# A change to a kernel

A Trainium2 kernel in Tile for eight cores. Each change is traced through the code before it is run; then its result is given, and at the end why.

## The inputs

From the reference program:

~~~python
kernel_name = 'mk_prb_d1_jaxref_r2_d10c29'
_drawn_inputs = setup_float32
def setup_float32(seed: int=0):
    np.random.seed(seed)
    _w = jnp.asarray
    def _L0_attn_setup():
        import jax, jax.numpy as jnp
        import numpy as np
        B, S, D, H = (4, 1024, 512, 16)
        HD = D // H
        key = jax.random.key(0)
        ks = jax.random.split(key, 5)
        s = 1.0 / np.sqrt(D)
        return {'x': jax.random.normal(ks[0], (B, S, D), dtype=jnp.float32), 'W_attn': jax.random.normal(ks[1], (D, 3 * D), dtype=jnp.float32) * s, 'b_attn': jnp.zeros((3 * D,), dtype=jnp.float32), 'W_proj': jax.random.normal(ks[2], (D, D), dtype=jnp.float32) * s, 'b_proj': jnp.zeros((D,), dtype=jnp.float32)}
    _L0_attn_in = _L0_attn_setup()
    def _L0_ffn_setup():
        import jax, jax.numpy as jnp
        import numpy as np
        BLOCK = 16
        _GRID = jnp.array([0.0, 0.5, 1.0, 1.5, 2.0, 3.0, 4.0, 6.0], dtype=jnp.float32)
        _MID = jnp.array([0.25, 0.75, 1.25, 1.75, 2.5, 3.5, 5.0], dtype=jnp.float32)
        def fp4_quant_dequant(x):
            shape = x.shape
            xb = x.reshape(shape[:-1] + (shape[-1] // BLOCK, BLOCK))
            scale = jnp.max(jnp.abs(xb), axis=-1, keepdims=True) / 6.0
            scale = jnp.maximum(scale, jnp.float32(1e-12))
            xn = xb / scale
            idx = jnp.searchsorted(_MID, jnp.abs(xn))
            q = _GRID[idx] * jnp.sign(xn) * scale
            return q.reshape(shape)
        def fp4_linear(x, w):
            xq = fp4_quant_dequant(x)
            wq = fp4_quant_dequant(w)
            return jnp.einsum('bsk,nk->bsn', xq, wq)
        key = jax.random.key(0)
        k1, k2, k3, k4 = jax.random.split(key, 4)
        H, I = (512, 1408)
        x = jax.random.normal(k1, (4, 2048, H), dtype=jnp.float32)
        w_gate = jax.random.normal(k2, (I, H), dtype=jnp.float32) * 0.02
        w_up = jax.random.normal(k3, (I, H), dtype=jnp.float32) * 0.02
        w_down = jax.random.normal(k4, (H, I), dtype=jnp.float32) * 0.02
        return {'x': x, 'w_gate': w_gate, 'w_up': w_up, 'w_down': w_down}
    _L0_ffn_in = _L0_ffn_setup()
    _d = {'L0_attn_x': _L0_attn_in['x'], 'L0_attn_W_attn': _L0_attn_in['W_attn'], 'L0_attn_b_attn': _L0_attn_in['b_attn'], 'L0_attn_W_proj': _L0_attn_in['W_proj'], 'L0_attn_b_proj': _L0_attn_in['b_proj'], 'L0_ffn_w_gate': _L0_ffn_in['w_gate'], 'L0_ffn_w_up': _L0_ffn_in['w_up'], 'L0_ffn_w_down': _L0_ffn_in['w_down']}
    _x0 = _d['L0_attn_x']
    _d['L0_attn_x'] = jax.random.normal(jax.random.fold_in(jax.random.key(0), 1), (8, 1024, 512), dtype=_x0.dtype)
    del _x0
    return _d
def setup_float32(seed=0):
    import zlib
    import numpy as np
    out = dict(_drawn_inputs(seed))
    spreads = {'L0_attn_b_attn': (0.0, 0.1), 'L0_attn_b_proj': (0.0, 0.1)}
    factors = {}
    for name, (base, spread) in spreads.items():
        noise = np.random.default_rng([zlib.crc32(name.encode()), seed]).standard_normal(out[name].shape)
        drawn = base * np.exp(spread * noise) if base else spread * noise
        out[name] = jnp.asarray(drawn.astype(out[name].dtype))
    for name, factor in factors.items():
        out[name] = (out[name] * factor).astype(out[name].dtype)
    return out
def setup_inputs():
    return {k: jnp.asarray(v).astype(jnp.bfloat16) for k, v in setup_float32(0).items()}
~~~

## The kernel

This version passes the check below.

~~~python
from contextlib import ExitStack
import concourse.bass as bass
from concourse import mybir
from concourse.libnrt import PhysicalAddress, get_dma_mask_from_physical, logical_to_physical_core_id
from concourse.masks import make_identity
BF = mybir.dt.bfloat16
F = mybir.dt.float32
F16 = mybir.dt.float16
I16 = mybir.dt.int16
I32 = mybir.dt.int32
A = mybir.AluOpType
ACT = mybir.ActivationFunctionType
X = mybir.AxisListType.X
S, D, H, HD, I = 1024, 512, 16, 32, 1408
NT = S // 128
SCALE = HD ** -0.5
SAFE = 110000.0
LIFT = 2.0**14
BITS9 = 1.5 * 2.0**32
RG = [list(range(8))]
def input_shard_spec():
    mesh = ("core_a", "core_b", "hbm")
    return {
        "L0_attn_x": (mesh, None, None),
        "L0_ffn_w_gate": (mesh, None),
        "L0_ffn_w_up": (mesh, None),
        "L0_ffn_w_down": (mesh, None),
    }
def quant_chain(nc, pool, src, dst, G, B, tag, floor=1e-12, off=False):
    N = G * 16 * B
    def v4(t, n=16):
        return t[:, : G * n * B].rearrange("p (g e b) -> p g e b", g=G, b=B)
    t0 = pool.tile([128, N], BF, name=f"q0{tag}")
    t1 = pool.tile([128, N], F16, name=f"q1{tag}")
    t2 = pool.tile([128, N], F16, name=f"q2{tag}")
    mm = pool.tile([128, N // 2], BF, name=f"q3{tag}")
    sc = pool.tile([128, G * B], BF, name=f"q4{tag}")
    rf = pool.tile([128, G * B], BF, name=f"q5{tag}")
    a = v4(t0)
    nc.vector.tensor_scalar(t0[:].bitcast(I16), src.bitcast(I16), 0x7FFF, None, op0=A.bitwise_and)
    yield
    m = v4(mm, 8)
    nc.vector.tensor_tensor(m, a[:, :, 0:8, :], a[:, :, 8:16, :], op=A.max)
    yield
    nc.vector.tensor_tensor(m[:, :, 0:4, :], m[:, :, 0:4, :], m[:, :, 4:8, :], op=A.max)
    nc.vector.tensor_tensor(m[:, :, 0:2, :], m[:, :, 0:2, :], m[:, :, 2:4, :], op=A.max)
    yield
    nc.vector.tensor_tensor(m[:, :, 0:1, :], m[:, :, 0:1, :], m[:, :, 1:2, :], op=A.max)
    s3 = sc[:].rearrange("p (g b) -> p g b", g=G)
    nc.vector.tensor_scalar(s3, m[:, :, 0, :], LIFT / 6.0, LIFT * floor, op0=A.mult, op1=A.max)
    with nc.allow_low_precision(reason="block scale reciprocal, rounded to bf16"):
        nc.vector.reciprocal(rf[:], sc[:])
    yield
    sb = s3[:, :, None, :].to_broadcast([128, G, 16, B])
    rb = rf[:].rearrange("p (g b) -> p g b", g=G)[:, :, None, :].to_broadcast([128, G, 16, B])
    srcv = src.rearrange("p (g e b) -> p g e b", g=G, b=B)
    nc.vector.tensor_tensor(v4(t1), srcv, rb, op=A.mult)
    yield
    nc.vector.tensor_scalar(t2[:].bitcast(I16), t1[:].bitcast(I16), BITS9, BITS9, op0=A.add, op1=A.subtract)
    yield
    eng = nc.gpsimd if off else nc.vector
    eng.tensor_tensor(dst.rearrange("p (g e b) -> p g e b", g=G, b=B), v4(t2), sb, op=A.mult)
    yield
def drain(gen):
    for _ in gen:
        pass
def kernel(tc, ins, outs):
    body(tc, ins, outs, force_slow=False)
def body(tc, ins, outs, force_slow):
    nc = tc.nc
    out = outs[0]
    x = ins["L0_attn_x"]
    es = ExitStack()
    with es:
        sb = es.enter_context(tc.sbuf_pool(name="sb", bufs=1))
        wallg = sb.tile([128, 8, 1408], BF, name="wallg")
        walld = sb.tile([128, 8, 704], BF, name="walld")
        xt = sb.tile([128, NT, 512], BF, name="xt")
        wpt = sb.tile([128, 4, 512], BF, name="wpt")
        xqT = sb.tile([128, 4, S], BF, name="xqT")
        qk = sb.tile([128, 8, S], BF, name="qk")
        vv = sb.tile([128, NT, H, 33], BF, name="vv")
        xc = sb.tile([128, NT, 512], F, name="xc")
        xn = sb.tile([128, NT, 512], BF, name="xn")
        sendg = sb.tile([128, 1408], BF, name="sendg")
        sendd = sb.tile([128, 704], BF, name="sendd")
        cb = sb.tile([128, 512], F, name="cb")
        flag = sb.tile([1, 1], I32, name="flag")
        wd = sb.tile([128, 704], BF, name="wd")
        wdp = sb.tile([128, 704], BF, name="wdp")
        wdq = sb.tile([128, 704], BF, name="wdq")
        ident = sb.tile([128, 128], BF, name="ident")
        dags = [nc.dram_tensor(f"ag{t}", [8, 128, 512], BF) for t in range(NT)]
        cc = es.enter_context(
            tc.collective(replica_groups=RG, shared_outs=[wallg[:], walld[:]] + [d[:] for d in dags], sems=NT + 2)
        )
        def tp(pool, dst, src, t0, t1, eng):
            for t in range(t0, t1, 2):
                pt = pool.tile([128, 4, 256], BF, name="pt")
                for u in range(2):
                    for kc in range(4):
                        nc.tensor.transpose(
                            pt[:, kc, 128 * u : 128 * u + 128], src[:, t + u, 128 * kc : 128 * kc + 128], ident[:]
                        )
                if eng is nc.scalar:
                    nc.scalar.copy(dst[:, :, 128 * t : 128 * t + 256], pt[:])
                else:
                    nc.vector.tensor_copy(dst[:, :, 128 * t : 128 * t + 256], pt[:])
        with (
            tc.manual_schedule(
                engines={
                    mybir.EngineType.PE,
                    mybir.EngineType.Activation,
                    mybir.EngineType.DVE,
                    mybir.EngineType.Pool,
                    mybir.EngineType.SP,
                }
            ),
            tc.sbuf_pool(name="pa", bufs=1) as pa,
            tc.psum_pool(name="ppa", bufs=3) as ppa,
        ):
            gu = pa.tile([128, 3, 512], BF, name="gu")
            wat = pa.tile([128, 4, 1536], BF, name="wat")
            brow = pa.tile([12, 128], BF, name="brow")
            bprow = pa.tile([1, 512], BF, name="bprow")
            nc.vector.memset(gu[64:128, 2, :], 0.0)
            xr = x[:, :, :].rearrange("o (t p) d -> p (o t) d", p=128)
            wg, wu = ins["L0_ffn_w_gate"], ins["L0_ffn_w_up"]
            wdn = ins["L0_ffn_w_down"]
            wsrc = ins["L0_attn_W_attn"][:, :].rearrange("(b kc el) n -> el b kc n", kc=4, el=4)
            nc.sync.dma_start(out=xt[:, 0:2, :], in_=xr[:, 0:2, :])
            nc.scalar.dma_start(out=xt[:, 2:4, :], in_=xr[:, 2:4, :])
            for el in range(4):
                eng = nc.scalar if el == 1 else nc.sync
                eng.dma_start(out=wat[32 * el : 32 * el + 32, :, 0:1024], in_=wsrc[el][:, :, 0:1024])
            nc.sync.dma_start(out=brow[:], in_=ins["L0_attn_b_attn"][:].rearrange("(c p) -> c p", p=128))
            nc.sync.dma_start(out=xt[:, 4:8, :], in_=xr[:, 4:8, :])
            nc.sync.dma_start(out=gu[:, 0, :], in_=wg[0:128, :])
            nc.sync.dma_start(out=gu[48:128, 1, :], in_=wu[0:80, :])
            nc.sync.dma_start(out=gu[0:48, 1, :], in_=wg[128:176, :])
            nc.sync.dma_start(out=gu[0:96, 2, :], in_=wu[80:176, :])
            for el in range(4):
                nc.sync.dma_start(out=wat[32 * el : 32 * el + 32, :, 1024:1536], in_=wsrc[el][:, :, 1024:1536])
            nc.sync.dma_start(out=wd[0:64, :], in_=wdn[:, 0:704])
            nc.sync.dma_start(out=wd[64:128, :], in_=wdn[:, 704:1408])
            nc.sync.dma_start(out=wpt[:], in_=ins["L0_attn_W_proj"][:, :].rearrange("(k p) n -> p k n", p=128))
            nc.sync.dma_start(out=bprow[:], in_=ins["L0_attn_b_proj"][:].rearrange("(o n) -> o n", o=1))
            make_identity(nc, ident[:])
            mhalf = pa.tile([128, NT], F, name="mhalf")
            nc.gpsimd.memset(mhalf[:], -0.5)
            ones = pa.tile([1, 128], BF, name="ones")
            nc.gpsimd.memset(ones[:], 1.0)
            blk = pa.tile([128, 4], BF, name="blk")
            nc.gpsimd.memset(blk[:], 0.0)
            for h in range(4):
                nc.gpsimd.memset(blk[32 * h : 32 * h + 32, h : h + 1], 1.0)
            nc.gpsimd.memset(vv[:, :, :, 32:33], 1.0)
            warm = pa.tile([128, 512], BF, name="warm")
            nc.vector.memset(warm[:], 0.0)
            st = pa.tile([128, NT, 6], F, name="st")
            ag = pa.tile([128, NT, 2], F, name="ag")
            rs = pa.tile([128, NT], F, name="rs")
            nb = pa.tile([128, NT], F, name="nb")
            xnT = pa.tile([128, 4, S], BF, name="xnT")
            def stats(t0, t1):
                for t in range(t0, t1):
                    nc.vector.bn_stats(st[:, t, :], xt[:, t, :])
                    nc.vector.bn_aggr(ag[:, t, :], st[:, t, :])
                nc.vector.tensor_scalar(rs[:, t0:t1], ag[:, t0:t1, 1], 1e-5, None, op0=A.add)
                nc.gpsimd.tensor_tensor(rs[:, t0:t1], rs[:, t0:t1], mhalf[:, t0:t1], op=A.pow)
            def offset(t0, t1):
                nc.vector.scalar_tensor_tensor(
                    nb[:, t0:t1], ag[:, t0:t1, 0], -1.0, rs[:, t0:t1], op0=A.mult, op1=A.mult
                )
            def apply(t, eng):
                o = xn[:, t, :].rearrange("p (e b) -> p b e", e=16)
                i = xt[:, t, :].rearrange("p (b e) -> p b e", e=16)
                if eng is nc.scalar:
                    nc.scalar.activation(o, i, ACT.Identity, scale=rs[:, t : t + 1], bias=nb[:, t : t + 1])
                else:
                    nc.vector.tensor_scalar(o, i, rs[:, t : t + 1], nb[:, t : t + 1], op0=A.mult, op1=A.add)
            bcol = pa.tile([128, 8], F, name="bcol")
            bvb = pa.tile([128, 4, 128], BF, name="bvb")
            wp = pa.tile([128, 1536], BF, name="wp")
            wq = pa.tile([128, 1536], BF, name="wq")
            for _ in range(10):
                ps = ppa.tile([128, 512], F, name="mm")
                nc.tensor.matmul(ps[:], warm[:, 0:128], warm[:], start=True, stop=True)
            nq = ppa.tile([128, 256], F, name="nq", bufs=1)
            sqs = [pa.tile([128, S], BF, name=f"sq{c}") for c in range(8)]
            def qk_chunk(c, hf):
                ps = ppa.tile([128, 512], F, name="mm")
                for kc in range(4):
                    nc.tensor.matmul(
                        ps[:],
                        wat[:, kc, 128 * c : 128 * c + 128],
                        xnT[:, kc, 512 * hf : 512 * hf + 512],
                        start=kc == 0,
                        stop=kc == 3,
                    )
                cs = slice(512 * hf, 512 * hf + 512)
                nc.scalar.activation(qk[:, c, cs], ps[:], ACT.Identity, bias=bcol[:, c : c + 1])
                nc.gpsimd.tensor_tensor(sqs[c][:, cs], qk[:, c, cs], qk[:, c, cs], op=A.mult)
            def norms(c, hf):
                for t in range(4 * hf, 4 * hf + 4):
                    j = 32 * c + 4 * t
                    nc.tensor.matmul(
                        nq[:, j : j + 4],
                        sqs[c][:, 128 * t : 128 * t + 128],
                        blk[:],
                        start=(c == 0 and t == 0),
                        stop=True,
                        skip_group_check=True,
                    )
            def v_tile(t):
                ps = ppa.tile([128, 512], F, name="mm")
                for kc in range(4):
                    nc.tensor.matmul(
                        ps[:],
                        xnT[:, kc, 128 * t : 128 * t + 128],
                        wat[:, kc, 1024:1536],
                        start=kc == 0,
                        stop=kc == 3,
                    )
                nc.scalar.copy(vv[:, t, :, 0:32], ps[:].rearrange("p (h d) -> p h d", d=32))
            def wcopy(k):
                nc.scalar.copy(
                    wp[:, 512 * k : 512 * k + 512].rearrange("p (e b) -> p b e", e=16),
                    gu[:, k, :].rearrange("p (b e) -> p b e", e=16),
                )
            def steps(gen, n):
                for _ in range(n):
                    next(gen, None)
            stats(0, 4)
            offset(0, 4)
            for t in range(4):
                apply(t, nc.vector if t % 2 else nc.scalar)
            tp(ppa, xnT, xn, 0, 2, nc.scalar)
            tp(ppa, xnT, xn, 2, 4, nc.vector)
            bps = ppa.tile([128, 12], BF, name="bps", bufs=1)
            nc.tensor.transpose(bps[:], brow[:], ident[0:12, 0:12])
            nc.vector.tensor_copy(bcol[:], bps[:, 0:8])
            nc.vector.tensor_copy(bvb[:], bps[:, 8:12, None].to_broadcast([128, 4, 128]))
            stats(4, 8)
            for c in range(4):
                qk_chunk(c, 0)
            wcopy(0)
            qk_chunk(4, 0)
            wcopy(1)
            wcopy(2)
            offset(4, 8)
            for t in range(4, 8):
                apply(t, nc.vector)
            qk_chunk(5, 0)
            qw = quant_chain(nc, pa, wp[:, 0:1536], wq[:, 0:1536], 3, 32, "w")
            steps(qw, 2)
            qk_chunk(6, 0)
            tp(ppa, xnT, xn, 4, 6, nc.scalar)
            qk_chunk(7, 0)
            tp(ppa, xnT, xn, 6, 8, nc.vector)
            drain(qw)
            qk_chunk(0, 1)
            norms(0, 0)
            nc.scalar.copy(
                wdp[:].rearrange("p (e b) -> p b e", e=16),
                wd[:].rearrange("p (b e) -> p b e", e=16),
            )
            for c in range(1, 6):
                qk_chunk(c, 1)
                norms(c, 0)
            for kp in range(2):
                pt = ppa.tile([128, 1024], BF, name="pt")
                for kk in range(2):
                    kc = 2 * kp + kk
                    for k in range(3):
                        n = 128 if k < 2 else 96
                        nc.tensor.transpose(
                            pt[:, 352 * kk + 128 * k : 352 * kk + 128 * k + n],
                            wq[0:n, 512 * k + 128 * kc : 512 * k + 128 * kc + 128],
                            ident[0:n, 0:n],
                        )
                nc.vector.tensor_copy(
                    sendg[:, 704 * kp : 704 * kp + 704].rearrange("p (k e b) -> p k e b", k=4, b=11),
                    pt[:, 0:704].rearrange("p (k b e) -> p k e b", k=4, b=11),
                )
            qk_chunk(6, 1)
            norms(6, 0)
            inc = cc.remote_dma_broadcast_einops(
                wallg[:], sendg[:], remote_sem=cc.sems[NT], repeat="R p f -> S p R f"
            )
            cc.wait_inc(cc.sems[NT], inc, acquire=[wallg[:]])
            qk_chunk(7, 1)
            norms(7, 0)
            for t in range(3):
                v_tile(t)
                for c in range(3 * t, min(8, 3 * t + 3)):
                    norms(c, 1)
            xq = pa.tile([128, 2, 512], BF, name="xq")
            qx = quant_chain(
                nc, pa, xn[:, 0:2, :].rearrange("p t d -> p (t d)"), xq[:].rearrange("p t d -> p (t d)"), 2, 32, "x"
            )
            steps(qx, 6)
            v_tile(3)
            v_tile(4)
            m2 = pa.tile([128, 2], BF, name="m2")
            nc.vector.tensor_reduce(m2[:], nq[:].rearrange("p (a n) -> p a n", a=2), axis=X, op=A.max)
            v_tile(5)
            mt = ppa.tile([1, 256], F, name="mm")
            nc.tensor.matmul(mt[:, 0:128], m2[:, 0:1], ident[:], start=True, stop=True)
            nc.tensor.matmul(mt[:, 128:256], m2[:, 1:2], ident[:], start=False, stop=True, skip_group_check=True)
            mx = pa.tile([1, 2], F, name="mx")
            nc.vector.tensor_reduce(mx[:], mt[:].rearrange("p (a n) -> p a n", a=2), axis=X, op=A.max)
            pr = pa.tile([1, 1], F, name="pr")
            nc.vector.tensor_tensor(pr[:], mx[:, 0:1], mx[:, 1:2], op=A.mult)
            nc.vector.tensor_scalar(flag[:], pr[:], -1.0 if force_slow else SAFE, None, op0=A.is_le)
            v_tile(6)
            cbp = ppa.tile([128, 512], F, name="mm")
            for c in range(4):
                nc.tensor.matmul(cbp[:], bvb[:, c, :], wpt[:, c, :], start=c == 0, stop=False)
            nc.tensor.matmul(cbp[:], ones[:], bprow[:], start=False, stop=True)
            nc.vector.tensor_copy(cb[:], cbp[:])
            drain(qx)
            v_tile(7)
            tp(ppa, xqT, xq, 0, 2, nc.vector)
        safe = nc.values_load(flag[0:1, 0:1], min_val=0, max_val=1)
        with tc.If(safe == 0):
            with tc.sbuf_pool(name="psl", bufs=1) as sl, tc.psum_pool(name="pps", bufs=1) as pps:
                ya = sl.tile([128, NT, 512], BF, name="ya")
                msk = sl.tile([128, 15, 128], BF, name="msk")
                nc.vector.memset(msk[:], 0.0)
                nc.gpsimd.affine_select(
                    msk[:], msk[:], pattern=[[-128, 15], [-1, 128]], compare_op=A.is_ge, fill=-1e37,
                    base=896, channel_multiplier=1,
                )
                with tc.For_i(0, NT, 1) as qt:
                    with tc.For_i(0, 4, 1) as c:
                        qs = sl.tile([128, 128], BF, name="qs")
                        nc.vector.tensor_copy(qs[:], qk[:, bass.ds(c, 1), bass.ds(qt * 128, 128)])
                        ks = sl.tile([128, S], BF, name="ks")
                        nc.vector.tensor_copy(ks[:], qk[:, bass.ds(c + 4, 1), :])
                        vs = sl.tile([128, NT, 4, 33], BF, name="vs")
                        nc.vector.tensor_copy(vs[:], vv[:, :, bass.ds(c * 4, 4), :])
                        ms = sl.tile([128, S], BF, name="ms")
                        nc.vector.tensor_copy(
                            ms[:].rearrange("p (a b) -> p a b", a=8), msk[:, bass.ds(7 - qt, 8), :]
                        )
                        y4 = sl.tile([128, 128], BF, name="y4")
                        for u in range(4):
                            sp = pps.tile([128, S], F, name="sp")
                            for k0 in (0, 512):
                                nc.tensor.matmul(
                                    sp[:, k0 : k0 + 512], qs[32 * u : 32 * u + 32, :],
                                    ks[32 * u : 32 * u + 32, k0 : k0 + 512], start=True, stop=True,
                                )
                            ss = sl.tile([128, S], F, name="ss")
                            nc.vector.tensor_tensor(ss[:], sp[:], ms[:], op=A.add)
                            nm = sl.tile([128, 1], F, name="nm")
                            nc.vector.tensor_reduce(nm[:], ss[:], axis=X, op=A.max)
                            nc.vector.tensor_scalar(nm[:], nm[:], -SCALE, None, op0=A.mult)
                            pb = sl.tile([128, S], BF, name="pb")
                            ls = sl.tile([128, 1], F, name="ls")
                            nc.scalar.activation(pb[:], ss[:], ACT.Exp, bias=nm[:], scale=SCALE, accum_out=ls[:])
                            ptp = pps.tile([128, S], BF, name="ptp")
                            for k in range(NT):
                                nc.tensor.transpose(
                                    ptp[:, 128 * k : 128 * k + 128], pb[:, 128 * k : 128 * k + 128], ident[:]
                                )
                            pts = sl.tile([128, S], BF, name="pts")
                            nc.vector.tensor_copy(pts[:], ptp[:])
                            yp = pps.tile([128, 32], F, name="yp")
                            for k in range(NT):
                                nc.tensor.matmul(
                                    yp[:], pts[:, 128 * k : 128 * k + 128], vs[:, k, u, 0:32],
                                    start=k == 0, stop=k == NT - 1,
                                )
                            nc.vector.reciprocal(ls[:], ls[:])
                            nc.vector.tensor_scalar(y4[:, 32 * u : 32 * u + 32], yp[:], ls[:], None, op0=A.mult)
                        nc.vector.tensor_copy(ya[:, bass.ds(qt, 1), bass.ds(c * 128, 128)], y4[:])
                with tc.For_i(0, NT, 1) as qt:
                    yr = sl.tile([128, 512], BF, name="yr")
                    nc.vector.tensor_copy(yr[:], ya[:, bass.ds(qt, 1), :])
                    ytp = pps.tile([128, 512], BF, name="ytp")
                    for kc in range(4):
                        nc.tensor.transpose(
                            ytp[:, 128 * kc : 128 * kc + 128], yr[:, 128 * kc : 128 * kc + 128], ident[:]
                        )
                    yts = sl.tile([128, 512], BF, name="yts")
                    nc.vector.tensor_copy(yts[:], ytp[:])
                    op = pps.tile([128, 512], F, name="op")
                    for kc in range(4):
                        nc.tensor.matmul(
                            op[:], yts[:, 128 * kc : 128 * kc + 128], wpt[:, kc, :], start=kc == 0, stop=kc == 3
                        )
                    nc.vector.tensor_tensor(
                        xt[:, bass.ds(qt, 1), :], xt[:, bass.ds(qt, 1), :], op[:, None, :], op=A.add
                    )
                nc.vector.memset(qk[:, 0:4, :], 0.0)
                nc.vector.memset(vv[:, :, :, 0:32], 0.0)
        pb2 = es.enter_context(tc.sbuf_pool(name="pb2", bufs=2))
        pp = es.enter_context(tc.psum_pool(name="pp", bufs=1))
        pid = nc.sync.partition_id()
        done = [0]
        ys = {}
        hTs = {}
        hbs = {}
        y_ready = set()
        xq_ready = {0, 1}
        def attention(tiles):
            t0, nt = tiles[0], len(tiles)
            q0, W = 128 * t0, 128 * nt
            nk = t0 + nt
            ya = pb2.tile([128, nt, 512], BF, name=f"ya{t0}", bufs=1)
            for j, t in enumerate(tiles):
                ys[t] = ya[:, j, :]
            steps = [(c, k) for c in range(4) for k in range(nk)]
            live = {}
            av = None
            LAG = 2
            for i in range(len(steps) + LAG):
                if i < len(steps):
                    c, k = steps[i]
                    lo = max(0, 128 * k - q0)
                    sp = pp.tile([128, 4, 512], F, name="sp")
                    for u in range(4):
                        nc.tensor.matmul(
                            sp[:, u, lo:W],
                            qk[32 * u : 32 * u + 32, 4 + c, 128 * k : 128 * k + 128],
                            qk[32 * u : 32 * u + 32, c, q0 + lo : q0 + W],
                            start=True,
                            stop=True,
                        )
                    pe = pb2.tile([128, 4, 384], BF, name="pe", bufs=4)
                    for u in (0, 2):
                        nc.scalar.activation(
                            pe[:, u : u + 2, lo:W], sp[:, u : u + 2, lo:W], ACT.Exp, scale=SCALE
                        )
                    if 128 * k >= q0:
                        nc.gpsimd.affine_select(
                            pe[:, :, lo : lo + 128], pe[:, :, lo : lo + 128], pattern=[[0, 4], [1, 128]],
                            compare_op=A.is_ge, fill=0.0, base=0, channel_multiplier=-1,
                        )
                    live[i] = pe
                    done[0] += W - lo + 160
                yield
                if i >= LAG:
                    c, k = steps[i - LAG]
                    pe = live.pop(i - LAG)
                    if k == 0:
                        av = pp.tile([128, 3, 4, 33], F, name="av")
                    for j in range(max(0, k - t0), nt):
                        for u in range(4):
                            nc.tensor.matmul(
                                av[:, j, u, :],
                                pe[:, u, 128 * j : 128 * j + 128],
                                vv[:, k, 4 * c + u, :],
                                start=(k == 0 and j == 0 and u == 0),
                                stop=True,
                                skip_group_check=True,
                            )
                    if k == nk - 1:
                        rl = pb2.tile([128, 3, 4], F, name="rl")
                        nc.vector.reciprocal(rl[:, 0:nt, :], av[:, 0:nt, :, 32])
                        nc.vector.tensor_tensor(
                            ya[:, :, 128 * c : 128 * c + 128].rearrange("p t (u d) -> p t u d", u=4),
                            av[:, 0:nt, :, 0:32],
                            rl[:, 0:nt, :, None].to_broadcast([128, nt, 4, 32]),
                            op=A.mult,
                        )
                        if c == 3:
                            y_ready.update(tiles)
                yield
        def gate_up(t):
            while t not in xq_ready:
                yield "blocked"
            hb = pb2.tile([128, 1408], BF, name="hb")
            hbs[t] = hb
            hv = hb[:].rearrange("p (f e b) -> p f e b", f=2, e=16)
            for g in range(4):
                gp = pp.tile([128, 352], F, name="gp")
                up = pp.tile([128, 352], F, name="up")
                for dst, o in ((gp, 0), (up, 176)):
                    for kc in range(4):
                        nc.tensor.matmul(
                            dst[:].rearrange("p (r n) -> p r n", r=2),
                            xqT[:, kc, 128 * t : 128 * t + 128],
                            wallg[:, 2 * g : 2 * g + 2, 352 * kc + o : 352 * kc + o + 176],
                            start=kc == 0,
                            stop=kc == 3,
                        )
                    if o == 0:
                        th = pb2.tile([128, 352], BF, name="th")
                        nc.scalar.activation(th[:], gp[:], ACT.Tanh, scale=0.5)
                        h1 = pb2.tile([128, 352], BF, name="h1")
                        nc.vector.scalar_tensor_tensor(h1[:], th[:], 1.0, gp[:], op0=A.add, op1=A.mult)
                        yield
                bo = 22 * (g % 2)
                nc.vector.tensor_tensor(
                    hv[:, g // 2, :, bo : bo + 22].rearrange("p e (r b) -> p e r b", r=2),
                    h1[:].rearrange("p (r e b) -> p e r b", r=2, e=16),
                    up[:].rearrange("p (r e b) -> p e r b", r=2, e=16),
                    op=A.mult,
                )
                yield
        def down(t, po, last):
            for c in range(11):
                nc.tensor.matmul(
                    po[:].rearrange("p (r n) -> p r n", r=8),
                    hTs[t][:, c, :],
                    walld[:, :, 64 * c : 64 * c + 64],
                    start=c == 0,
                    stop=last and c == 10,
                )
                if c % 3 == 2:
                    yield
        pending = []
        def send_out(t, po, batch=1):
            ot = pb2.tile([128, 512], BF, name="ot", bufs=4)
            nc.vector.tensor_tensor(ot[:], po[:], xc[:, t, :], op=A.add)
            pending.append((t, ot))
            if len(pending) < batch:
                return
            todo = pending[:]
            pending.clear()
            for arm in tc.SwitchCoreId([mybir.EngineType.Pool]):
                rank = arm.logical % 8
                root = logical_to_physical_core_id(arm.logical - rank, arm.node_id_4, trn_type="TRN2")
                mask = get_dma_mask_from_physical(int(arm) % 128, root)
                pa0 = PhysicalAddress.from_phys(root, node_id=arm.node_id_4)
                for tt, o in todo:
                    if rank == 0:
                        cc.wait_inc(cc.sems[tt], 80, acquire=[dags[tt][1:8]])
                    else:
                        cc.remote_dma(
                            dags[tt][rank],
                            o[:],
                            remote_sem=cc.sems[tt],
                            pid=pa0.pnc,
                            routing_id=pa0.rid,
                            dma_engine_mask=mask,
                        )
            with tc.If(pid == 0):
                for tt, o in todo:
                    nc.sync.dma_start(out=out[0, 128 * tt : 128 * tt + 128, :], in_=o[:])
                    nc.sync.dma_start(out=out[1:8, 128 * tt : 128 * tt + 128, :], in_=dags[tt][1:8])
        def y_transposed(t, bank="ms"):
            pt = pp.tile([128, 4, 128], BF, name=bank)
            for kc in range(4):
                nc.tensor.transpose(pt[:, kc, :], ys[t][:, 128 * kc : 128 * kc + 128], ident[:])
            yT = pb2.tile([128, 4, 128], BF, name="yT")
            nc.vector.tensor_copy(yT[:], pt[:])
            return yT
        def project(po, yT, first):
            for kc in range(4):
                nc.tensor.matmul(po[:], yT[:, kc, :], wpt[:, kc, :], start=first and kc == 0, stop=kc == 3)
        early = []
        def ffn_rest(t):
            hq = pb2.tile([128, 1408], BF, name="hq")
            yield from quant_chain(nc, pb2, hbs[t][:], hq[:], 2, 44, "h", floor=2e-12)
            hT = pb2.tile([128, 11, 128], BF, name="hT")
            for c0, c1 in ((0, 6), (6, 11)):
                pt = pp.tile([128, 6, 128], BF, name="ms")
                for c in range(c0, c1):
                    nc.tensor.transpose(pt[:, c - c0, :], hq[:, 128 * c : 128 * c + 128], ident[:])
                if c0:
                    nc.scalar.copy(hT[:, c0:c1, :], pt[:, 0 : c1 - c0, :])
                else:
                    nc.vector.tensor_copy(hT[:, c0:c1, :], pt[:, 0 : c1 - c0, :])
                yield
            hTs[t] = hT
            combined = t >= 4
            while combined and t not in y_ready:
                yield "blocked"
            if combined:
                yT = y_transposed(t)
                yield
            po = pp.tile([128, 512], F, name="ms")
            yield from down(t, po, not combined)
            if combined:
                project(po, yT, False)
                yield
                send_out(t, po)
            else:
                nc.vector.tensor_tensor(xc[:, t, :], xc[:, t, :], po[:], op=A.add)
                early.append(t)
            yield
        def quant_x(t):
            xq = pb2.tile([128, 2, 512], BF, name="xq2")
            yield from quant_chain(
                nc, pb2, xn[:, t : t + 2, :].rearrange("p t d -> p (t d)"), xq[:].rearrange("p t d -> p (t d)"),
                2, 32, "y",
            )
            pt = pp.tile([128, 4, 256], BF, name="ms")
            for u in range(2):
                for kc in range(4):
                    nc.tensor.transpose(
                        pt[:, kc, 128 * u : 128 * u + 128], xq[:, u, 128 * kc : 128 * kc + 128], ident[:]
                    )
            nc.vector.tensor_copy(xqT[:, :, 128 * t : 128 * t + 256], pt[:])
            xq_ready.update((t, t + 1))
            yield
        def residual(t):
            nc.gpsimd.tensor_tensor(xc[:, t, :], xt[:, t, :], cb[:], op=A.add)
        def down_weights():
            nc.scalar.copy(
                wdp[:].rearrange("p (e b) -> p b e", e=16), wd[:].rearrange("p (b e) -> p b e", e=16)
            )
            yield from quant_chain(nc, pb2, wdp[:], wdq[:], 1, 44, "d")
            pt = pp.tile([128, 384], BF, name="ms")
            for c in range(5):
                nc.tensor.transpose(pt[:, 64 * c : 64 * c + 64], wdq[0:64, 128 * c : 128 * c + 128], ident[0:64, 0:64])
            nc.tensor.transpose(pt[0:64, 320:384], wdq[0:64, 640:704], ident[0:64, 0:64])
            nc.vector.tensor_scalar(sendd[:, 0:320], pt[:, 0:320], 0.5, None, op0=A.mult)
            nc.vector.tensor_scalar(sendd[0:64, 320:384], pt[0:64, 320:384], 0.5, None, op0=A.mult)
            yield
            pt2 = pp.tile([128, 384], BF, name="ms")
            nc.tensor.transpose(pt2[64:128, 0:64], wdq[64:128, 0:64], ident[64:128, 64:128])
            for c in range(5):
                o = 64 + 128 * c
                nc.tensor.transpose(
                    pt2[:, 64 * c + 64 : 64 * c + 128], wdq[64:128, o : o + 128], ident[64:128, 64:128]
                )
            nc.vector.tensor_scalar(sendd[64:128, 320:384], pt2[64:128, 0:64], 0.5, None, op0=A.mult)
            nc.vector.tensor_scalar(sendd[:, 384:704], pt2[:, 64:384], 0.5, None, op0=A.mult)
            inc = cc.remote_dma_broadcast_einops(
                walld[:], sendd[:], remote_sem=cc.sems[NT + 1], repeat="R p f -> S p R f"
            )
            cc.wait_inc(cc.sems[NT + 1], inc, acquire=[walld[:]])
            yield
        def finish(t, bank0="ms", bank1="ms"):
            yT = y_transposed(t, bank0)
            yield
            po = pp.tile([128, 512], F, name=bank1)
            project(po, yT, True)
            yield
            send_out(t, po)
            yield
        def chain(*gens):
            for g in gens:
                yield from g()
        order = [0, 1, 2, 3, 5, 6, 7, 4]
        fa = chain(*[(lambda t=t: gate_up(t)) for t in order])
        def rest():
            work = [lambda: down_weights(), lambda: quant_x(2)]
            for n, t in enumerate(order):
                work.append(lambda t=t: ffn_rest(t))
                if n in (1, 2):
                    work.append(lambda t=2 * n + 2: quant_x(t))
            tail = [2, 3, 0, 1]
            while work or tail:
                if tail and tail[0] in y_ready:
                    t = tail.pop(0)
                    yield from finish(t, *{0: ("gp", "up"), 1: ("ms", "gp")}.get(t, ()))
                elif work:
                    yield from work.pop(0)()
                else:
                    yield "blocked"
        fb = rest()
        att = chain(lambda: attention([5, 6, 7]), lambda: attention([2, 3, 4]), lambda: attention([0, 1]))
        n_fa = 64
        n_fb = 9 + 4 * 14 + 4 * 15 + 27 + 6
        total = 0
        for t0, nt in ((5, 3), (2, 3), (0, 2)):
            for k in range(t0 + nt):
                total += 4 * (128 * nt - max(0, 128 * (k - t0)) + 160)
        da = db = i = 0
        more = True
        while more:
            more = next(att, "end") != "end"
            a_goal = min(n_fa, 9 + n_fa * done[0] / (0.95 * total))
            while da < a_goal:
                if next(fa, "end") in ("end", "blocked"):
                    break
                da += 1
            next(att, None)
            if 3 <= i < 3 + NT:
                residual(order[i - 3])
            i += 1
            b_goal = min(n_fb, n_fb * done[0] / (1.0 * total))
            while db < b_goal:
                if next(fb, "end") in ("end", "blocked"):
                    break
                db += 1
        drain(fa)
        drain(fb)
~~~

## The check

Each version is built for the chip and then run in the instruction-level simulator with its race detector on. The run must end, and the outputs must be finite and agree with the reference within bounds. A version can fail by a data race, a semaphore race, a deadlock, NaN or inf, wrong values, a read of memory that it has not written, or a refusal by the build. The simulator fills memory that was never written with NaN and refuses most reads of bytes that still belong to an earlier tile. Tile gives a tile its slot at its first write; tiles of one tag take their slots in the order in which the code first writes them, while other ready work may be reordered; a deadlock over slots is found when the kernel is built.

## Change 1, to the kernel above

~~~diff
--- before.py
+++ after.py
@@ -666,7 +666,7 @@
         more = True
         while more:
             more = next(att, "end") != "end"
-            a_goal = min(n_fa, 9 + n_fa * done[0] / (0.95 * total))
+            a_goal = min(n_fa, 9 + n_fa * done[0] / (1.0 * total))
             while da < a_goal:
                 if next(fa, "end") in ("end", "blocked"):
                     break
~~~

### Trace

1. The diff has one hunk. In the driver loop, `a_goal = min(n_fa, 9 + n_fa * done[0] / (0.95 * total))` gets the divisor `1.0 * total`. No tile, shape, bank, semaphore or index is named. It changes how many `next(fa)` calls fall in each trip, hence the emission order of gate_up code relative to attention and `fb`. Tags touched through order: `gp`, `up`, `hb`, `th`, `h1` from fa; `ms`, `hq`, `hT` and the final `gp`/`up` uses from fb.

2. Numbers. `total` for (5,3): W=384, nk=8, sum over k of 384-max(0,128(k-5))+160 = 8·544-(128+256) = 3968, times 4 = 15872. For (2,3): 5·544-384 = 2336, times 4 = 9344. For (0,2): 2·416-128 = 704, times 4 = 2816. Total 28032. `done` adds `W - lo + 160`, the same terms, so it ends at 28032.

3. Pace of fa. Trip 1: done=544, old goal 9+64·544/26630=10.3, new 9+1.24=10.2; the loop runs while da<goal, so 11 both times. Midway, done=14016: old 9+33.7=42.7, new 41. At the cap of 64: old needs done=22886, new needs 24090. The fa lag is thus at most about 2 to 3 steps.

4. Does fa still finish its yields? gate_up has 4 groups with 2 yields, so 8 per tile and 64 for 8 tiles; `n_fa = 64` agrees. Blocked yields break without counting. `drain(fa)` finishes any remainder. The 64th `next` ends at tile 4's last yield, with all its instructions emitted.

5. Question: can fb read `hbs[t]` before gate_up(t) made it, a KeyError, or before its final write? `ffn_rest(t)` calls `quant_chain(..., hbs[t][:], ...)` with no guard. fb order: down_weights (6 chain yields... counted: the chain yields after abs, max, two maxes, scale, mult, round, final = 7, then 2 = 9), quant_x(2) 7+1=8, then ffn_rest(0). So ffn_rest(0) starts after 17 fb steps. n_fb = 9+56+60+27+6 = 158. Goal 17 is passed at done≈3016; by then fa ≥ 9+6.9, so 16, two tiles complete. hbs[0] is complete at da=8. This closes for tile 0.

6. Later tiles. ffn_rest early: 7+2+down yields (c=2,5,8: 3)+1 = 13. Starts: tile0 at 17, tile1 at 30, then quant_x(4) 8, tile2 at 51, quant_x(6), tile3 at 72, tile5 at 85, combined tiles 7+2+1+3+1+1 = 15: tile6 at 100, tile7 at 115, tile4 at 130, apart from finish steps (4 each), which only delay. Fraction f at start and fa count 9+64f: tile1 0.19→21, needs 16; tile2 0.323→29, needs 24; tile3 0.456→38, needs 32; tile5 0.538→43, needs 40; tile6 0.633→49, needs 48; tile7 0.728→55, needs 56.

7. The tile7 margin needs care. Step 115 complete means `next` number 116 begins the chain; db<goal with db=115 needs goal>115, f>0.7278, fa goal >55.58, so da=56 when fa is unblocked, since the loop ceils. Tile7 is complete after the 56th next. For tile6: f>0.633, goal>49.5, da=50. Finish steps: tiles 2,3 join y_ready near f=0.9, so no help earlier. Tile4 at 130: f>0.823, goal>61.7, da=62, needs 64. Two short unless something delays it.

8. Does tile4 really begin there? A combined tile 5 needs y_ready, filled by attention([5,6,7]) at its c==3 end, two steps after done reaches 15872 (f=0.566). tile5 begins at 85 (f=.538), blocks after 9 steps at 94 (f=.595), already ready. Tile4 needs attention([2,3,4]), ending f=25216/28032=0.8995. At its start, f≈.823, `hbs[4]` exists (da=62 ≥ 57) but the chain's first reads are emitted before gate_up steps 63 and 64.

9. Does the final part of hb come later? The write of group g=3, f-half 1, bo=22 happens after the 7th yield, that is in the 64th next; g=2's in the 62nd. With da=62 group 3 of tile 4 is unwritten when `tensor_scalar(t0..., src...)` reads all 1408 columns. Under 0.95: goal 9+64·.823/.95=64.4, capped at 64, so it was written. Granularity: f jumps by 544/28032=.0194 per trip in this region. Goal>63 needs f>.84375, tile4's start needs f>.8228. Grid: f=(15872+cumulative)/28032; per c the five steps are 544,544,544,416,288. After c=2 done 22880 (.8162); next 23424 (.8356): a_goal 62.48, da=63; b_goal 132.0, passing 130. So chain starts at da=63, group 3 unwritten.

10. Blocked extras: fa's quant_x waits settled earlier (xq_ready 4..7 at step 72). Blocked `fb` breaks do not count and would only delay db; none occurs by step 9's counts. tail finishing tiles 2,3 need f≈.90, later.

11. The read of hb columns from group 3 is emitted ahead of their write, in a slot last holding tile 6's hb (two bufs), so the bytes are another tile's or unwritten. The forecast is a refused read, certain in emission order.

Verdict before the run: it reads memory that it has not written, or goes out of bounds (chance of passing: 8 in 100).

### Result

The version read memory that it had not written, or went out of bounds.

~~~text
concourse.bass_interp.WorkerFailure: Worker process crashed during simulation: 1 (exit code 1), 2 (exit code 1), 3 (exit code 1), 4 (exit code 1), 5 (exit code 1), 6 (exit code 1), 7 (exit code 1), 8 (exit code 1)
Worker 1 raised RuntimeError: Attempt to read data for sbuf tensor hb_3518 (id: 292) accessed memory that's potentially conflicting with
- hb_1915 (line 475, id: 228)
(The other workers' errors are in this exception's `raised`, and on stderr.)
~~~

## Trying a fix

Steps 8, 9 and 11 found this: `hb_3518` is tile 4's `hb`, read before its last group is written, and `hb_1915`, likely tile 6's, still owns those bytes. `ffn_rest` needs a guard on finished `hb` tiles, as `xq_ready` gives `gate_up`; pacing alone guarantees nothing.

~~~diff
--- before.py
+++ after.py
@@ -406,4 +406,5 @@
         y_ready = set()
         xq_ready = {0, 1}
+        hb_ready = set()
         def attention(tiles):
             t0, nt = tiles[0], len(tiles)
@@ -501,4 +502,6 @@
                     op=A.mult,
                 )
+                if g == 3:
+                    hb_ready.add(t)
                 yield
         def down(t, po, last):
@@ -555,4 +558,6 @@
         early = []
         def ffn_rest(t):
+            while t not in hb_ready:
+                yield "blocked"
             hq = pb2.tile([128, 1408], BF, name="hq")
             yield from quant_chain(nc, pb2, hbs[t][:], hq[:], 2, 44, "h", floor=2e-12)
~~~

The chain for tile 4 now starts only after the 64th step of `fa`, one trip later, at done 23968. The flag is set before the last yield, so the cap of 64 does not hide it. No cycle arises: the `quant_x` calls that `gate_up` needs precede the blocked work, and `drain(fa)` runs before `drain(fb)`. Tiles keep their order within each tag. The remaining risk is a different fault hidden by this one. Chance of passing: 93 in 100.

The patched version passed the check.

The run confirms that the `hb_ready` guard ends the refused read with `1.0 * total` kept; the patched version was not run on a chip. It cures the fault and adds no order beyond the one needed: in the trip at done = 23424, the three `fb` steps that began tile 4's chain (131 to 133) now come a trip later. `residual(t)` is still placed before the readers of `xc` by the trip count `i` alone, and deserves a like guard.

## Why change 1 failed

The rule comes from the code: a consumer must be emitted after its producer's last write, and nothing tied `ffn_rest(t)` to the end of `gate_up(t)`. Before the change, the faster pace alone protected tile 4: the goal was already 63.29 at done = 22592, so the 64th step of `fa` came two trips before the chain began at done = 23424. Not run on a chip: Tile would keep the emitted order, so tile 4 would take its block scales in group 3 from tile 6's leftovers and give wrong results.

The trace in hindsight. The cause was reached; step 9 decided it. False words: step 6, "finish steps (4 each)": `finish` has 3 yields. Step 7, "Two short": `da` is 63, one short, as step 9 found. Step 8, "before gate_up steps 63 and 64": only step 64 is outstanding. Its "da=62", which step 9 repeats before it places the grid, is the same count, one too low. None of these changes the finding, since no finish step comes before tile 4's chain, and with `da` at 63 step 64, which writes group 3, is still outstanding when that chain starts. Step 11's slot claim, tile 6, agrees with the message, but the message names no tile. The pass of the patched version bears out the missing guard; which pair of tiles the message means remains likely.

To carry over. When a pacing constant between two interleaved generators changes, compute the step counts of both at each consumer's first read, including the last tile, and look for a guard that says the producer's final write was emitted.
